# A change to a kernel

A Trainium2 kernel in raw Bass. Each change is traced through the code before it is run; then its result is given, and at the end why.

## The inputs

The reference program's inputs, by name, type and shape:

~~~text
L0_attn_X: float32 [16, 512, 128]
L0_attn_Wq: float32 [128, 128]
L0_attn_bq: float32 [128]
L0_attn_Wk: float32 [128, 128]
L0_attn_bk: float32 [128]
L0_attn_Wv: float32 [128, 128]
L0_attn_bv: float32 [128]
L0_ffn_gate_weight: float32 [8, 128]
L0_ffn_gate_bias: float32 [8]
L0_ffn_up_weights: float32 [8, 64, 128]
L0_ffn_down_weights: float32 [8, 128, 64]
L0_ffn_shared_up_weight: float32 [256, 128]
L0_ffn_shared_down_weight: float32 [128, 256]
~~~

## The kernel

This version passes the check below. Lines that stand in the diff are not repeated here, as marked.

~~~python
from contextlib import ExitStack
import concourse.bass as bass
from concourse import mybir
ALU = mybir.AluOpType
ACT = mybir.ActivationFunctionType
# ... lines 6 to 17 stand in the diff
    NB = up.shape[1]
    NX = gateT.shape[1]
    SH = NB - 4
    GROUP = NX // 2
    SCALE = float(E) ** -0.5
    S_AT = [sum(T - P * i for i in range(j)) for j in range(NT + 1)]
    with ExitStack() as ctx:
        def sb(name, shape, dt=F32):
            return ctx.enter_context(nc.sbuf_tensor(name, shape, dt))
        def pb(name, cols=512):
            return ctx.enter_context(nc.psum_tensor(name, [P, cols], F32))
        def sem(name):
            return ctx.enter_context(nc.semaphore(name))
        def row(vector):
            return vector.rearrange("(a n) -> a n", a=1)
        def column(vector):
            return vector.rearrange("(p a) -> p a", a=1)
        def tokens(tensor, k):
            return tensor[bass.ds(k, 1)].rearrange("a (t p) e -> p (a t) e", p=P)
        wq_sb, wk_sb = sb("wq_sb", [P, E]), sb("wk_sb", [P, E])
        wvr = sb("wvr", [P, E + 1])
        bq_sb, bk_sb = sb("bq_sb", [P, 1]), sb("bk_sb", [P, 1])
        bq_wide = sb("bq_wide", [P, P])
        bvr = sb("bvr", [P, E + 1])
        m_sb = sb("m_sb", [P, E])
        c_sb = sb("c_sb", [P, 1])
        gate_sb = sb("gate_sb", [P, NX])
# ... lines 45 to 54 stand in the diff
        v_sb = sb("v_sb", [P, NT, E + 1])
        vn = sb("vn", [P, NT, E])
        probsT = sb("probsT", [P, S_AT[NT]])
        neg_max, shift = sb("neg_max", [P, NT]), sb("shift", [P, NT])
# ... lines 59 to 70 stand in the diff
        one_plus = sb("one_plus", [P, NT, NX])
        score = sb("score", [P, NT, NX])
        biased = sb("biased", [P, NT, NX])
        pair_max, pair_min = sb("pair_max", [P, 2 * NT, 2]), sb("pair_min", [P, 2 * NT, 2])
        top1, low_max, high_min = sb("top1", [P, 2 * NT]), sb("low_max", [P, 2 * NT]), sb("high_min", [P, 2 * NT])
        top2 = sb("top2", [P, 2 * NT])
        group_score = sb("group_score", [P, NT, 2])
        group_mask = sb("group_mask", [P, NT, 2])
        masked = sb("masked", [P, NT, NX])
        diff = sb("diff", [P, NT, NX, NX])
        ahead = sb("ahead", [P, NT, NX, NX])
        rank = sb("rank", [P, NT, NX])
# ... lines 83 to 93 stand in the diff
        bank_h = [pb("bank_h0"), pb("bank_h1")]
        weights_in = sem("weights_in")
# ... lines 96 to 101 stand in the diff
        s_made, max_set, shift_set = sem("s_made"), sem("max_set"), sem("shift_set")
# ... lines 103 to 117 stand in the diff
                eng.wait_ge(signal, count)
        def after_alone(eng, signal, per, k, n):
            count = k * per + n
# ... lines 121 to 127 stand in the diff
            step(1, 1, 0)
            with eng.Fori(1, SEQ // 2) as turn:
                step(turn * 2, 0, turn)
                step(turn * 2 + 1, 1, turn)
            step(SEQ, 0, SEQ // 2, attention=False)
        block = ctx.enter_context(nc.Block())
        @block.sync
        def _(sp):
            sp.dma_start(wq_sb[:], Wq).then_inc(weights_in, 16)
            sp.dma_start(wk_sb[:], Wk).then_inc(weights_in, 16)
            sp.dma_start(bq_sb[:], column(bq)).then_inc(weights_in, 16)
            sp.dma_start(bk_sb[:], column(bk)).then_inc(weights_in, 16)
            sp.dma_start(xT[0][:], XT[0]).then_inc(xT_in[0], 16)
            sp.dma_start(wvr[:, 0:E], WvT).then_inc(weights_in, 16)
            sp.dma_start(bvr[:, 0:E], row(bv).to_broadcast([P, E])).then_inc(weights_in, 16)
            sp.dma_start(x_sb[0][:], tokens(X, 0)).then_inc(x_in[0], 16)
            sp.dma_start(gate_sb[:], gateT).then_inc(weights_in, 16)
            sp.dma_start(gbias[:], row(gate_bias).to_broadcast([P, NX])).then_inc(weights_in, 16)
            sp.dma_start(up_sb[:], up).then_inc(weights_in, 16)
            sp.dma_start(down_sb[:], down).then_inc(weights_in, 16)
            sp.dma_start(xT[1][:], XT[1]).then_inc(xT_in[1], 16)
            sp.dma_start(x_sb[1][:], tokens(X, 1)).then_inc(x_in[1], 16)
            def load(k, par):
                after(sp, s_made, NT, k - 2, NT)
                sp.dma_start(xT[par][:], XT[bass.ds(k, 1)].rearrange("a p t -> (a p) t")).then_inc(xT_in[par], 16)
                after(sp, y_set, 1, k - 2, 1)
                sp.dma_start(x_sb[par][:], tokens(X, k)).then_inc(x_in[par], 16)
            def store(k, par):
                after(sp, z_set, 1, k, 1)
                sp.dma_start(tokens(out, k), z_out[par][:]).then_inc(stored[par], 16)
            with sp.Fori(1, SEQ // 2) as turn:
                load(turn * 2, 0)
                store(turn * 2 - 2, 0)
                load(turn * 2 + 1, 1)
                store(turn * 2 - 1, 1)
            store(SEQ - 2, 0)
            store(SEQ - 1, 1)
            for par in range(2):
                sp.wait_ge(stored[par], 16 * (SEQ // 2))
        @block.gpsimd
        def _(pool):
# ... lines 169 to 220 stand in the diff
            act.wait_ge(setup_made, 1)
            act.mul(m_sb[:], bank_a[:, 0:E], SCALE)
            act.mul(c_sb[:], bank_a[:, E:E + 1], SCALE)
# ... lines 224 to 229 stand in the diff
                    n = T - P * j
                    after(act, shift_set, NT, k, j + 1)
                    after(act, o_made, 1, k, 0)
                    act.activation(probsT[:, S_AT[j]:S_AT[j] + n], bank_s[j % 2][:, 0:n], ACT.Exp,
# ... lines 234 to 275 stand in the diff
                    links[0] += 1
                    instruction.then_inc(route, 1)
                    after(dve, route, ROUTE, m, links[0])
                after(dve, exp_neg_set, 1, m, 1)
                link(dve.tensor_scalar(one_plus[:], exp_neg[:], 1.0, None, ALU.add))
                link(dve.reciprocal(score[:], one_plus[:]))
                link(dve.tensor_tensor(biased[:], score[:], gbias[:].unsqueeze(1).to_broadcast([P, NT, NX]), ALU.add))
                fours = biased[:].rearrange("p t (g i) -> p (t g) i", i=GROUP)
                dve.tensor_tensor(pair_max[:], fours[:, :, 0:2], fours[:, :, 2:4], ALU.max)
                link(dve.tensor_tensor(pair_min[:], fours[:, :, 0:2], fours[:, :, 2:4], ALU.min))
                dve.tensor_tensor(top1[:], pair_max[:, :, 0], pair_max[:, :, 1], ALU.max)
                dve.tensor_tensor(low_max[:], pair_max[:, :, 0], pair_max[:, :, 1], ALU.min)
                link(dve.tensor_tensor(high_min[:], pair_min[:, :, 0], pair_min[:, :, 1], ALU.max))
                link(dve.tensor_tensor(top2[:], low_max[:], high_min[:], ALU.max))
                link(dve.tensor_tensor(group_score[:].rearrange("p t g -> p (t g)"), top1[:], top2[:], ALU.add))
                dve.tensor_tensor(group_mask[:, :, 0], group_score[:, :, 0], group_score[:, :, 1], ALU.is_ge)
                link(dve.tensor_tensor(group_mask[:, :, 1], group_score[:, :, 0], group_score[:, :, 1], ALU.is_lt))
                link(dve.tensor_tensor(masked[:].rearrange("p t (g i) -> p (t g) i", i=GROUP), fours,
                                       group_mask[:].rearrange("p t g -> p (t g)").unsqueeze(2).to_broadcast([P, 2 * NT, GROUP]),
                                       ALU.mult))
                link(dve.tensor_tensor(diff[:], masked[:].unsqueeze(2).to_broadcast([P, NT, NX, NX]),
                                       masked[:].unsqueeze(3).to_broadcast([P, NT, NX, NX]), ALU.subtract))
                link(dve.tensor_tensor(ahead[:].rearrange("p t e j -> p t (e j)"), diff[:].rearrange("p t e j -> p t (e j)"),
                                       tie[:].rearrange("p e j -> p (e j)").unsqueeze(1).to_broadcast([P, NT, NX * NX]), ALU.is_ge))
                link(dve.tensor_reduce(rank[:], ahead[:], AX.X, ALU.add))
                link(dve.scalar_tensor_tensor(out=chosen[:], in0=rank[:], scalar=2.0, in1=score[:], op0=ALU.is_lt, op1=ALU.mult))
# ... lines 302 to 316 stand in the diff
                        after(dve, rootT_kept, 1, m, 1)
                        dve.scalar_tensor_tensor(out=g_sb[b % 2][:], in0=bank_h[b % 2][:], scalar=0.0, in1=rootT[:],
                                                 op0=ALU.max, op1=ALU.mult).then_inc(g_set, 1)
                def values(n, bank):
                    after(dve, v_made, 2, k, n + 1)
                    after(dve, v_scaled, 1, k, 0)
                    dve.tensor_tensor(v_sb[:, 2 * n:2 * n + 2, :], bank[:, 0:2 * (E + 1)].rearrange("p (t e) -> p t e", t=2),
                                      bvr[:].unsqueeze(1).to_broadcast([P, 2, E + 1]), ALU.add).then_inc(v_kept, 1)
                def key_shift(j):
                    after(dve, s_made, NT, k, j + 1)
                    dve.reduce_max(neg_max[:, j:j + 1], bank_s[j % 2][:, 0:T - P * j], AX.X, negate=True).then_inc(max_set, 1)
                    after(dve, max_set, NT, k, j + 1)
                    after(dve, v_kept, 2, k, j // 2 + 1)
                    dve.tensor_scalar(shift[:, j:j + 1], neg_max[:, j:j + 1], v_sb[:, j, E:E + 1], v_sb[:, j, E:E + 1],
                                      ALU.subtract, ALU.add).then_inc(shift_set, 1)
                def token_stats(seq, src, n, bn, done):
                    for t in range(NT):
                        last = dve.bn_stats(stats[n][:, t, :], src[:, t, :])
                    last.then_inc(bn, 1)
                    after_alone(dve, bn, 1, seq, 1)
# ... lines 337 to 377 stand in the diff
            pe.wait_ge(weights_in, 16 * 10)
            pe.wait_ge(bq_spread, 1)
            pe.matmul(bank_a[:, 0:E], wk_sb[:], wq_sb[:], start=True, stop=True)
            pe.matmul(bank_a[:, E:E + 1], wq_sb[:], bk_sb[:], start=True, stop=True)
# ... lines 382 to 400 stand in the diff
                        tile = 2 * n + t
                        last = pe.matmul(bank[:, t * (E + 1):(t + 1) * (E + 1)], xT[par][:, tile * P:(tile + 1) * P], wvr[:],
                                         start=True, stop=True)
                    last.then_inc(v_made, 1)
                def scores(j):
                    n = T - P * j
                    after(pe, exp_done, NT, k, j - 1)
                    pe.matmul(bank_s[j % 2][:, 0:n], wT[:, j * P:(j + 1) * P], xT[par][:, j * P:T], start=True, stop=False,
# ... lines 409 to 449 stand in the diff
                            last = pe.matmul(bank_o[:, t * E:(t + 1) * E], probsT[:, at:at + P], vn[:, j, :],
# ... lines 451 to 477 stand in the diff
    import concourse.bacc as bacc
    from concourse.bass_utils import run_bass_kernel_spmd
    a = {name: np.asarray(value) for name, value in inputs.items()}
    X = a["L0_attn_X"]
    seq, t, e = X.shape
    routed_up, routed_down = a["L0_ffn_up_weights"], a["L0_ffn_down_weights"]
    nx, width, h = routed_up.shape
    share = P // nx
    shared_up, shared_down = a["L0_ffn_shared_up_weight"], a["L0_ffn_shared_down_weight"]
    up = np.concatenate([
        shared_up.reshape(-1, P, h).transpose(2, 0, 1),
        routed_up.reshape(nx, width // share, share, h).transpose(3, 1, 0, 2).reshape(h, width // share, P)], 1)
    down = np.concatenate([
        shared_down.reshape(h, -1, P).transpose(2, 1, 0),
        routed_down.reshape(nx, h, width // share, share).transpose(0, 3, 2, 1).reshape(P, width // share, h)], 1)
    arrays = {
        "X": X, "XT": X.transpose(0, 2, 1), "Wq": a["L0_attn_Wq"], "Wk": a["L0_attn_Wk"], "WvT": a["L0_attn_Wv"].T,
        "bq": a["L0_attn_bq"], "bk": a["L0_attn_bk"], "bv": a["L0_attn_bv"], "gateT": a["L0_ffn_gate_weight"].T,
        "gate_bias": a["L0_ffn_gate_bias"], "up": up, "down": down,
    }
    arrays = {name: np.ascontiguousarray(value) for name, value in arrays.items()}
    nc = bacc.Bacc("TRN2", target_bir_lowering=False, num_devices=1)
    args = {name: nc.dram_tensor(name, value.shape, F32, kind="ExternalInput").ap() for name, value in arrays.items()}
    args["out"] = nc.dram_tensor("out", X.shape, F32, kind="ExternalOutput").ap()
    layer_program(nc, **args)
    return run_bass_kernel_spmd(nc, [arrays], core_ids=[0]).results[0]["out"]
~~~

## The check

Each version is built for the chip and then run in the instruction-level simulator with its race detector on. The run must end, and the outputs must be finite and agree with the reference within bounds. A version can fail by a data race, a semaphore race, a deadlock, NaN or inf, wrong values, a read of memory that it has not written, or a refusal by the build. The simulator fills memory that was never written with NaN and refuses most reads of bytes that still belong to an earlier tile.

## Change 1, to the kernel above

~~~diff
--- before.py
+++ after.py
@@ -6,12 +6,19 @@
 AX = mybir.AxisListType
 F32 = mybir.dt.float32
 BF16 = mybir.dt.bfloat16
+F16 = mybir.dt.float16
+I32 = mybir.dt.int32
 P = 128
 EPS_LN = 1e-5
 EPS_TOPK = 1e-20
 ROUTED_SCALE = 2.5
 MASKED = -1e30
 SMALLEST = 1.17549435e-38
+EXPONENT_BITS = 0x7F800000
+WEIGHT_FLOOR = 1e-18
+UNIT_FLOOR = 1e-30
+RMAX = bass.bass_isa.ReduceOp.max
+HI, LO = 0, 1
 def layer_program(nc, X, XT, Wq, Wk, WvT, bq, bk, bv, gateT, gate_bias, up, down, out):
     SEQ, T, E = X.shape
     NT = T // P
@@ -45,10 +52,17 @@
         gbias = sb("gbias", [P, NX])
         up_sb = sb("up_sb", [P, NB, P])
         down_sb = sb("down_sb", [P, NB, E])
+        gate_parts = sb("gate_parts", [P, 2, NX], F16)
+        up_parts = sb("up_parts", [P, 2, NB, P], F16)
+        down_parts = sb("down_parts", [P, 2, NB, E], F16)
+        largest, largest_all = sb("largest", [P, 3]), sb("largest_all", [P, 3])
+        floor2, over2 = sb("floor2", [P, 3]), sb("over2", [P, 3])
+        neg_gate_unit, up_unit2, ffn_unit = sb("neg_gate_unit", [P, 1]), sb("up_unit2", [P, 1]), sb("ffn_unit", [P, 1])
         ident = sb("ident", [P, P])
         ident16, mask16 = sb("ident16", [P, P], BF16), sb("mask16", [P, P], BF16)
         tie = sb("tie", [P, NX, NX])
-        half, minus_half = sb("half", [P, NT * NX]), sb("minus_half", [P, NT])
+        minus_half, eps_ln = sb("minus_half", [P, NT]), sb("eps_ln", [P, NT])
+        weight_floor = sb("weight_floor", [P, 1])
         x_sb = [sb(f"x_sb{i}", [P, NT, E]) for i in range(2)]
         xT = [sb(f"xT{i}", [P, T]) for i in range(2)]
         wT = sb("wT", [P, T])
@@ -59,12 +73,11 @@
         prob_sum, prob_inv = sb("prob_sum", [P, NT]), sb("prob_inv", [P, NT])
         y_sb = sb("y_sb", [P, NT, E])
         x1 = [sb(f"x1_{i}", [P, NT, E]) for i in range(2)]
-        x1T = sb("x1T", [P, T])
+        x1T = sb("x1T", [P, 2, T], F16)
         z_sb = sb("z_sb", [P, NT, E])
         z_out = [sb(f"z_out{i}", [P, NT, E]) for i in range(2)]
         stats = [sb(f"stats{i}", [P, NT, 6]) for i in range(2)]
         mean_var = [sb(f"mean_var{i}", [P, NT, 2]) for i in range(2)]
-        neg_mean = [sb(f"neg_mean{i}", [P, NT]) for i in range(2)]
         var_eps = [sb(f"var_eps{i}", [P, NT]) for i in range(2)]
         rstd = [sb(f"rstd{i}", [P, NT]) for i in range(2)]
         exp_neg = sb("exp_neg", [P, NT, NX])
@@ -83,11 +96,14 @@
         chosen = sb("chosen", [P, NT, NX])
         weight_sum, weight_den, weight_inv = sb("weight_sum", [P, NT]), sb("weight_den", [P, NT]), sb("weight_inv", [P, NT])
         weight = sb("weight", [P, NT, NX])
-        root = sb("root", [P, NT, NX])
-        root_wide = sb("root_wide", [P, NT, NX, P // NX])
+        log_weight, root_guess = sb("log_weight", [P, NT, NX]), sb("root_guess", [P, NT, NX])
+        guess2, newton = sb("guess2", [P, NT, NX]), sb("newton", [P, NT, NX])
+        guess_weight = sb("guess_weight", [P, NT, NX])
+        root = sb("root", [P, NT * NX, P // NX])
         rootT = sb("rootT", [P, T])
         g_sb = [sb(f"g_sb{i}", [P, T]) for i in range(2)]
-        r2 = [sb(f"r2_{i}", [P, T]) for i in range(3)]
+        r2_sb = [sb(f"r2_sb{i}", [P, T]) for i in range(2)]
+        r2 = [sb(f"r2_{i}", [P, 2, T], F16) for i in range(3)]
         bank_a, bank_b = pb("bank_a"), pb("bank_b")
         bank_s = [pb("bank_s0"), pb("bank_s1")]
         bank_o, bank_y = pb("bank_o"), pb("bank_y")
@@ -96,6 +112,7 @@
         x_in = [sem(f"x_in{i}") for i in range(2)]
         xT_in = [sem(f"xT_in{i}") for i in range(2)]
         stored = [sem(f"stored{i}") for i in range(2)]
+        parts_set, largest_set = sem("parts_set"), sem("largest_set")
         pool_const, bq_spread, setup_made, setup_kept = sem("pool_const"), sem("bq_spread"), sem("setup_made"), sem("setup_kept")
         w_made, w_kept = sem("w_made"), sem("w_kept")
         v_made, v_kept, v_scaled = sem("v_made"), sem("v_kept"), sem("v_scaled")
@@ -103,15 +120,18 @@
         exp_done, inv_set, o_made = sem("exp_done"), sem("inv_set"), sem("o_made")
         y_set, y_bn = sem("y_set"), sem("y_bn")
         y_stats, y_scale, x1_set = sem("y_stats"), sem("y_scale"), sem("x1_set")
-        x1T_made, x1T_kept = sem("x1T_made"), sem("x1T_kept")
+        x1T_made, x1T_hi, x1T_lo = sem("x1T_made"), sem("x1T_hi"), sem("x1T_lo")
         logits_made, exp_neg_set = sem("logits_made"), sem("exp_neg_set")
         route, weight_set = sem("route"), sem("weight_set")
-        root_set, root_spread = sem("root_set"), sem("root_spread")
+        log_set, guess_set, root_set = sem("log_set"), sem("guess_set"), sem("root_set")
         rootT_made, rootT_kept = sem("rootT_made"), sem("rootT_kept")
-        h_made, g_set, r2_set, down_done = sem("h_made"), sem("g_set"), sem("r2_set"), sem("down_done")
+        h_made, g_set, r2_square = sem("h_made"), sem("g_set"), sem("r2_square")
+        r2_hi, r2_lo, down_done = sem("r2_hi"), sem("r2_lo"), sem("down_done")
         z_sum, z_bn = sem("z_sum"), sem("z_bn")
         z_stats, z_scale, z_set = sem("z_stats"), sem("z_scale"), sem("z_set")
+        PARTS = 13
         ROUTE = 16
+        PRODUCTS = ((HI, HI), (LO, HI), (HI, LO))
         def after(eng, signal, per, k, n):
             count = k * per + n
             if not isinstance(count, int) or count > 0:
@@ -121,7 +141,7 @@
             if not isinstance(count, int):
                 count = eng.lower_val(count)
             if not isinstance(count, int) or count > 0:
-                eng.wait_ge(pool_const, 9)
+                eng.wait_ge(pool_const, 8)
                 eng.wait_ge(signal, count)
         def run(eng, step):
             step(0, 0, 0, experts=False)
@@ -169,52 +189,48 @@
             pool.memset(ident[:], 0.0).then_inc(pool_const, 1)
             pool.memset(mask16[:], 0.0).then_inc(pool_const, 1)
             pool.memset(tie[:], SMALLEST).then_inc(pool_const, 1)
-            pool.memset(half[:], 0.5).then_inc(pool_const, 1)
-            pool.memset(minus_half[:], -0.5).then_inc(pool_const, 1)
-            pool.wait_ge(pool_const, 5)
+            pool.memset(minus_half[:], -0.5)
+            pool.memset(eps_ln[:], EPS_LN).then_inc(pool_const, 1)
+            pool.wait_ge(pool_const, 4)
             pool.affine_select(out=ident[:], in_=ident[:], compare_op=ALU.not_equal, fill=1.0, base=0,
                                pattern=[[-1, P]], channel_multiplier=1).then_inc(pool_const, 1)
             pool.affine_select(out=mask16[:], in_=mask16[:], compare_op=ALU.is_ge, fill=MASKED, base=0,
                                pattern=[[1, P]], channel_multiplier=-1).then_inc(pool_const, 1)
             pool.affine_select(out=tie[:], in_=tie[:], compare_op=ALU.is_ge, fill=0.0, base=0,
                                pattern=[[-1, NX], [1, NX]], channel_multiplier=0).then_inc(pool_const, 1)
-            pool.wait_ge(pool_const, 8)
+            pool.wait_ge(pool_const, 7)
             pool.tensor_copy(ident16[:], ident[:]).then_inc(pool_const, 1)
-            def normalise(k, n, src, dst, scale_set, done):
-                pool.tensor_scalar(neg_mean[n][:], mean_var[n][:, :, 0], -1.0, 0.0, ALU.mult, ALU.add)
-                pool.tensor_scalar(var_eps[n][:], mean_var[n][:, :, 1], 1.0, EPS_LN, ALU.mult, ALU.add)\
-                    .then_inc(scale_set, 1)
+            pool.wait_ge(largest_set, 1)
+            pool.partition_all_reduce(largest_all[:], largest[:], P, RMAX).then_inc(largest_set, 1)
+            def token_scale(k, n, stats_set, scale_set, normalised):
+                after(pool, stats_set, 1, k, 1)
+                after(pool, normalised, 1, k, 0)
+                pool.tensor_tensor(var_eps[n][:], mean_var[n][:, :, 1], eps_ln[:], ALU.add).then_inc(scale_set, 1)
                 after(pool, scale_set, 2, k, 1)
                 pool.tensor_tensor(rstd[n][:], var_eps[n][:], minus_half[:], ALU.pow).then_inc(scale_set, 1)
-                after_alone(pool, scale_set, 2, k, 2)
-                for t in range(NT):
-                    last = pool.tensor_scalar(dst[:, t, :], src[:, t, :], neg_mean[n][:, t:t + 1],
-                                              rstd[n][:, t:t + 1], ALU.add, ALU.mult)
-                last.then_inc(done, 1)
             def step(k, par, half_k, attention=True, experts=True):
-                m, m_par = k - 1, 1 - par
-                m_half = half_k - 1 + par
-                if experts:
-                    after(pool, weight_set, 1, m, 1)
-                    after(pool, rootT_made, 1, m, 0)
-                    pool.tensor_tensor(root[:], weight[:], half[:].rearrange("p (t e) -> p t e", e=NX), ALU.pow)\
-                        .then_inc(root_set, 1)
-                    after_alone(pool, root_set, 1, m, 1)
-                    pool.tensor_copy(root_wide[:], root[:].unsqueeze(3).to_broadcast([P, NT, NX, P // NX]))\
-                        .then_inc(root_spread, 1)
+                m = k - 1
+                def low_part(b):
+                    after(pool, r2_hi, NB, m, b + 1)
+                    pool.tensor_tensor(r2[b % 3][:, LO], r2_sb[b % 2][:], r2[b % 3][:, HI], ALU.subtract).then_inc(r2_lo, 1)
+                if experts:
+                    low_part(0)
+                    low_part(1)
                 if attention:
                     after(pool, inv_set, 1, k, 1)
                     after(pool, v_kept, 2, k, 2)
                     after(pool, o_made, 1, k, 0)
                     pool.tensor_tensor(vn[:], v_sb[:, :, 0:E], prob_inv[:].unsqueeze(2).to_broadcast([P, NT, E]), ALU.mult)\
                         .then_inc(v_scaled, 1)
-                    after_alone(pool, y_stats, 1, k, 1)
-                    after_alone(pool, z_sum, 1, k - 2, 1)
-                    normalise(k, 0, y_sb, x1[par], y_scale, x1_set)
-                if experts:
-                    after_alone(pool, z_stats, 1, m, 1)
-                    after_alone(pool, stored[m_par], 16, m_half, 0)
-                    normalise(m, 1, z_sb, z_out[m_par], z_scale, z_set)
+                if experts:
+                    low_part(2)
+                if attention:
+                    token_scale(k, 0, y_stats, y_scale, x1_set)
+                if experts:
+                    low_part(3)
+                    low_part(4)
+                    low_part(5)
+                    token_scale(m, 1, z_stats, z_scale, z_set)
             run(pool, step)
         @block.scalar
         def _(act):
@@ -224,6 +240,7 @@
             act.mul(wvr[:, E:E + 1], bank_a[:, E + 1:E + 2], SCALE)
             act.mul(bvr[:, E:E + 1], bank_a[:, E + 2:E + 3], SCALE).then_inc(setup_kept, 1)
             act.wait_ge(setup_kept, 1)
+            act.wait_ge(parts_set, PARTS)
             def step(k, par, half_k, attention=True, experts=True):
                 m = k - 1
                 def exponentials(j):
@@ -234,42 +251,73 @@
                                    bias=shift[:, j:j + 1], accum_out=prob_sum[:, j:j + 1]).then_inc(exp_done, 1)
                 def square(b):
                     after(act, g_set, NB, m, b + 1)
+                    after(act, r2_lo, NB, m, b - 1)
+                    act.activation(r2_sb[b % 2][:], g_sb[b % 2][:], ACT.Square).then_inc(r2_square, 1)
+                    after(act, r2_square, NB, m, b + 1)
                     after(act, down_done, NB, m, b - 2)
-                    act.activation(r2[b % 3][:], g_sb[b % 2][:], ACT.Square).then_inc(r2_set, 1)
+                    act.copy(r2[b % 3][:, HI], r2_sb[b % 2][:]).then_inc(r2_hi, 1)
+                if attention:
+                    after(act, w_made, 1, k, 1)
+                    act.activation(wT[:], bank_a[:], ACT.Identity, bias=c_sb[:, 0:1]).then_inc(w_kept, 1)
                 if experts:
                     after(act, logits_made, 1, m, 1)
                     after(act, weight_set, 1, m, 0)
-                    act.activation(exp_neg[:], bank_a[:, 0:NT * NX].rearrange("p (t e) -> p t e", e=NX), ACT.Exp,
-                                   scale=-1.0).then_inc(exp_neg_set, 1)
-                if attention:
-                    after(act, w_made, 1, k, 1)
-                    act.activation(wT[:], bank_a[:], ACT.Identity, bias=c_sb[:, 0:1]).then_inc(w_kept, 1)
-                if experts:
+                    act.activation(exp_neg[:], bank_o[:, 0:NT * NX].rearrange("p (t e) -> p t e", e=NX), ACT.Exp,
+                                   scale=neg_gate_unit[:, 0:1]).then_inc(exp_neg_set, 1)
                     square(0)
+                if attention:
+                    exponentials(0)
+                if experts:
                     square(1)
                 if attention:
-                    exponentials(0)
                     exponentials(1)
-                if experts:
+                    exponentials(2)
+                    exponentials(3)
+                if experts:
+                    after(act, weight_set, 1, m, 1)
+                    act.activation(log_weight[:], weight[:], ACT.Ln, bias=weight_floor[:, 0:1]).then_inc(log_set, 1)
+                    after(act, log_set, 1, m, 1)
+                    after(act, root_set, 4, m, 0)
+                    act.activation(root_guess[:], log_weight[:], ACT.Exp, scale=-0.5).then_inc(guess_set, 1)
                     after(act, rootT_made, 1, m, 1)
                     after(act, g_set, NB, m, 0)
-                    act.copy(rootT[:], bank_b[:]).then_inc(rootT_kept, 1)
-                if attention:
-                    exponentials(2)
-                    exponentials(3)
-                if experts:
+                    act.copy(rootT[:], bank_a[:]).then_inc(rootT_kept, 1)
                     for b in range(2, NB):
                         square(b)
                 if attention:
                     after(act, x1T_made, 1, k, 1)
-                    act.copy(x1T[:], bank_b[:]).then_inc(x1T_kept, 1)
+                    act.copy(x1T[:, HI], bank_b[:]).then_inc(x1T_hi, 1)
             run(act, step)
         @block.vector
         def _(dve):
             dve.wait_ge(weights_in, 16 * 10)
             dve.tensor_copy(bq_wide[:], bq_sb[:, 0:1].to_broadcast([P, P])).then_inc(bq_spread, 1)
             dve.wait_ge(setup_kept, 1)
-            dve.wait_ge(pool_const, 9)
+            dve.wait_ge(pool_const, 8)
+            dve.memset(weight_floor[:], WEIGHT_FLOOR)
+            for n, w in enumerate((gate_sb, up_sb, down_sb)):
+                flat = w[:] if n == 0 else w[:].rearrange("p b c -> p (b c)")
+                last = dve.tensor_reduce(largest[:, n:n + 1], flat, AX.X, ALU.max, apply_absolute_value=True)
+            last.then_inc(largest_set, 1)
+            dve.wait_ge(largest_set, 2)
+            parts = [0]
+            def prepared(instruction):
+                parts[0] += 1
+                instruction.then_inc(parts_set, 1)
+                dve.wait_ge(parts_set, parts[0])
+            prepared(dve.tensor_scalar(largest[:], largest_all[:], UNIT_FLOOR, None, ALU.max))
+            prepared(dve.tensor_scalar(floor2[:].bitcast(I32), largest[:].bitcast(I32), EXPONENT_BITS, None, ALU.bitwise_and))
+            prepared(dve.reciprocal(over2[:], floor2[:]))
+            prepared(dve.tensor_scalar(over2[:], over2[:], 0.5, None, ALU.mult))
+            prepared(dve.tensor_scalar(neg_gate_unit[:], floor2[:, 0:1], -2.0, None, ALU.mult))
+            prepared(dve.tensor_tensor(up_unit2[:], floor2[:, 1:2], floor2[:, 1:2], ALU.mult))
+            prepared(dve.scalar_tensor_tensor(out=ffn_unit[:], in0=up_unit2[:], scalar=8.0, in1=floor2[:, 2:3],
+                                              op0=ALU.mult, op1=ALU.mult))
+            for n, (w, halves) in enumerate(((gate_sb, gate_parts), (up_sb, up_parts), (down_sb, down_parts))):
+                prepared(dve.tensor_scalar(halves[:, HI], w[:], over2[:, n:n + 1], None, ALU.mult))
+                prepared(dve.scalar_tensor_tensor(out=halves[:, LO], in0=w[:], scalar=over2[:, n:n + 1], in1=halves[:, HI],
+                                                  op0=ALU.mult, op1=ALU.subtract))
+            assert parts[0] == PARTS
             def router(m):
                 links = [0]
                 def link(instruction):
@@ -302,15 +350,28 @@
                 link(dve.tensor_reduce(weight_sum[:], chosen[:], AX.X, ALU.add))
                 link(dve.tensor_scalar(weight_den[:], weight_sum[:], EPS_TOPK, 1.0 / ROUTED_SCALE, ALU.add, ALU.mult))
                 link(dve.reciprocal(weight_inv[:], weight_den[:]))
-                after(dve, root_set, 1, m, 0)
                 dve.tensor_tensor(weight[:], chosen[:], weight_inv[:].unsqueeze(2).to_broadcast([P, NT, NX]), ALU.mult)\
                     .then_inc(weight_set, 1)
                 assert links[0] == ROUTE
+            def root_of_weight(m):
+                after(dve, guess_set, 1, m, 1)
+                dve.tensor_tensor(guess_weight[:], root_guess[:], weight[:], ALU.mult).then_inc(root_set, 1)
+                after(dve, root_set, 4, m, 1)
+                dve.tensor_tensor(guess2[:], guess_weight[:], root_guess[:], ALU.mult).then_inc(root_set, 1)
+                after(dve, root_set, 4, m, 2)
+                dve.tensor_scalar(newton[:], guess2[:], -0.5, 1.5, ALU.mult, ALU.add).then_inc(root_set, 1)
+                after(dve, root_set, 4, m, 3)
+                after(dve, rootT_made, 1, m, 0)
+                wide = [P, NT * NX, P // NX]
+                dve.tensor_tensor(root[:], newton[:].rearrange("p t e -> p (t e)").unsqueeze(2).to_broadcast(wide),
+                                  guess_weight[:].rearrange("p t e -> p (t e)").unsqueeze(2).to_broadcast(wide),
+                                  ALU.mult).then_inc(root_set, 1)
             def step(k, par, half_k, attention=True, experts=True):
                 m, m_par = k - 1, 1 - par
+                m_half = half_k - 1 + par
                 def gated(b):
                     after(dve, h_made, NB, m, b + 1)
-                    after(dve, r2_set, NB, m, b - 1)
+                    after(dve, r2_square, NB, m, b - 1)
                     if b < SH:
                         dve.tensor_scalar(g_sb[b % 2][:], bank_h[b % 2][:], 0.0, None, ALU.max).then_inc(g_set, 1)
                     else:
@@ -337,41 +398,58 @@
                     for t in range(NT):
                         last = dve.bn_aggr(mean_var[n][:, t, :], stats[n][:, t, :])
                     last.then_inc(done, 1)
+                def normalise(seq, src, n, dst, scale_set, done):
+                    after(dve, scale_set, 2, seq, 2)
+                    for t in range(NT):
+                        last = dve.tensor_scalar(dst[:, t, :], src[:, t, :], mean_var[n][:, t, 0:1], rstd[n][:, t:t + 1],
+                                                 ALU.subtract, ALU.mult)
+                    last.then_inc(done, 1)
                 if experts:
                     router(m)
                     gated(0)
+                if attention:
+                    key_shift(0)
+                if experts:
                     gated(1)
                 if attention:
-                    values(0, bank_b)
-                    key_shift(0)
+                    values(0, bank_a)
                     key_shift(1)
-                    values(1, bank_a)
+                    values(1, bank_b)
                     key_shift(2)
                     key_shift(3)
                 if experts:
+                    root_of_weight(m)
+                if attention:
+                    after(dve, exp_done, NT, k, NT)
+                    dve.reciprocal(prob_inv[:], prob_sum[:]).then_inc(inv_set, 1)
+                if experts:
                     gated(2)
                     gated(3)
                 if attention:
-                    after(dve, exp_done, NT, k, NT)
-                    dve.reciprocal(prob_inv[:], prob_sum[:]).then_inc(inv_set, 1)
-                if experts:
-                    gated(4)
-                if attention:
                     after(dve, o_made, 1, k, 1)
                     after(dve, x_in[par], 16, half_k, 16)
-                    after(dve, x1_set, 1, k, 0)
                     dve.tensor_tensor(y_sb[:].rearrange("p t e -> p (t e)"), bank_o[:],
                                       x_sb[par][:].rearrange("p t e -> p (t e)"), ALU.add).then_inc(y_set, 1)
                     after(dve, y_set, 1, k, 1)
                     token_stats(k, y_sb, 0, y_bn, y_stats)
                 if experts:
+                    gated(4)
+                if attention:
+                    normalise(k, y_sb, 0, x1[par], y_scale, x1_set)
+                if experts:
                     gated(5)
+                if attention:
+                    after(dve, x1T_hi, 1, k, 1)
+                    dve.tensor_tensor(x1T[:, LO], bank_b[:], x1T[:, HI], ALU.subtract).then_inc(x1T_lo, 1)
+                if experts:
                     after(dve, down_done, NB, m, NB)
-                    after(dve, z_set, 1, m, 0)
-                    dve.tensor_tensor(z_sb[:].rearrange("p t e -> p (t e)"), bank_y[:],
-                                      x1[m_par][:].rearrange("p t e -> p (t e)"), ALU.add).then_inc(z_sum, 1)
+                    dve.scalar_tensor_tensor(out=z_sb[:].rearrange("p t e -> p (t e)"), in0=bank_y[:], scalar=ffn_unit[:, 0:1],
+                                             in1=x1[m_par][:].rearrange("p t e -> p (t e)"), op0=ALU.mult, op1=ALU.add)\
+                        .then_inc(z_sum, 1)
                     after(dve, z_sum, 1, m, 1)
                     token_stats(m, z_sb, 1, z_bn, z_stats)
+                    after(dve, stored[m_par], 16, m_half, 0)
+                    normalise(m, z_sb, 1, z_out[m_par], z_scale, z_set)
             run(dve, step)
         @block.tensor
         def _(pe):
@@ -382,19 +460,25 @@
             pe.matmul(bank_a[:, E + 1:E + 2], wk_sb[:], bq_sb[:], start=True, stop=True)
             pe.matmul(bank_a[:, E + 2:E + 3], bq_wide[:], bk_sb[:], start=True, stop=True).then_inc(setup_made, 1)
             pe.wait_ge(setup_kept, 1)
-            pe.wait_ge(pool_const, 9)
+            pe.wait_ge(pool_const, 8)
             def step(k, par, half_k, attention=True, experts=True):
                 m = k - 1
                 def up_block(b):
-                    after(pe, x1T_kept, 1, m, 1)
+                    if b == 0:
+                        after(pe, x1T_lo, 1, m, 1)
                     after(pe, g_set, NB, m, b - 1)
-                    pe.matmul(bank_h[b % 2][:], up_sb[:, b, :], x1T[:], start=True, stop=True).then_inc(h_made, 1)
+                    for n, (w, x) in enumerate(PRODUCTS):
+                        last = pe.matmul(bank_h[b % 2][:], up_parts[:, w, b], x1T[:, x], start=(n == 0), stop=(n == 2))
+                    last.then_inc(h_made, 1)
                 def down_block(b):
-                    after(pe, r2_set, NB, m, b + 1)
-                    after(pe, z_sum, 1, m, 0)
-                    for t in range(NT):
-                        last = pe.matmul(bank_y[:, t * E:(t + 1) * E], r2[b % 3][:, t * P:(t + 1) * P], down_sb[:, b, :],
-                                         start=(b == 0 and t == 0), stop=(b == NB - 1), skip_group_check=True)
+                    after(pe, r2_lo, NB, m, b + 1)
+                    if b == 0:
+                        after(pe, z_sum, 1, m, 0)
+                    for t in range(NT):
+                        for n, (w, r) in enumerate(PRODUCTS):
+                            last = pe.matmul(bank_y[:, t * E:(t + 1) * E], r2[b % 3][:, r, t * P:(t + 1) * P],
+                                             down_parts[:, w, b], start=(b == 0 and t == 0 and n == 0),
+                                             stop=(b == NB - 1 and n == 2), skip_group_check=True)
                     last.then_inc(down_done, 1)
                 def values(n, bank):
                     for t in range(2):
@@ -409,41 +493,47 @@
                               skip_group_check=True)
                     pe.matmul(bank_s[j % 2][:, 0:P], ident16[:], mask16[:], start=False, stop=True,
                               skip_group_check=True).then_inc(s_made, 1)
+                def x1_transposed():
+                    after(pe, x1_set, 1, k, 1)
+                    after(pe, v_kept, 2, k, 2)
+                    for t in range(NT):
+                        last = pe.transpose(bank_b[:, t * P:(t + 1) * P], x1[par][:, t, :], ident[:])
+                    last.then_inc(x1T_made, 1)
                 if attention:
                     after(pe, xT_in[par], 16, half_k, 16)
-                    after(pe, exp_neg_set, 1, k, 0)
+                    after(pe, rootT_kept, 1, k - 1, 0)
                     pe.matmul(bank_a[:], m_sb[:], xT[par][:], start=True, stop=True).then_inc(w_made, 1)
                 if experts:
+                    after(pe, x1T_lo, 1, m, 1)
+                    after(pe, y_set, 1, m, 1)
+                    for t in range(NT):
+                        for n, (w, x) in enumerate(PRODUCTS):
+                            last = pe.matmul(bank_o[:, t * NX:(t + 1) * NX], x1T[:, x, t * P:(t + 1) * P], gate_parts[:, w],
+                                             start=(n == 0), stop=(n == 2))
+                    last.then_inc(logits_made, 1)
                     up_block(0)
-                    up_block(1)
-                if attention:
-                    after(pe, x1T_kept, 1, k, 0)
-                    values(0, bank_b)
+                if attention:
                     after(pe, w_kept, 1, k, 1)
                     scores(0)
+                if experts:
+                    up_block(1)
+                if attention:
+                    values(0, bank_a)
                     scores(1)
-                    values(1, bank_a)
-                if experts:
-                    after(pe, root_spread, 1, m, 1)
-                    if attention:
-                        after(pe, v_kept, 2, k, 1)
-                    else:
-                        after(pe, x1T_kept, 1, m, 1)
-                    for t in range(NT):
-                        last = pe.transpose(bank_b[:, t * P:(t + 1) * P], root_wide[:, t].rearrange("p e c -> p (e c)"), ident[:])
-                    last.then_inc(rootT_made, 1)
+                    after(pe, x1T_lo, 1, k, 0)
+                    values(1, bank_b)
+                    scores(2)
+                if experts:
                     down_block(0)
+                if attention:
+                    scores(3)
+                if experts:
                     down_block(1)
-                if attention:
-                    scores(2)
-                    scores(3)
-                if experts:
                     up_block(2)
-                    up_block(3)
                 if attention:
                     after(pe, v_scaled, 1, k, 1)
                     after(pe, exp_done, NT, k, NT)
-                    after(pe, y_set, 1, k, 0)
+                    after(pe, exp_neg_set, 1, k, 0)
                     for t in range(NT):
                         for j in range(t + 1):
                             at = S_AT[j] + (t - j) * P
@@ -451,27 +541,23 @@
                                              start=(j == 0), stop=(j == t))
                     last.then_inc(o_made, 1)
                 if experts:
+                    up_block(3)
+                    after(pe, root_set, 4, m, 4)
+                    if attention:
+                        after(pe, v_kept, 2, k, 1)
+                    for t in range(NT):
+                        last = pe.transpose(bank_a[:, t * P:(t + 1) * P],
+                                            root[:, t * NX:(t + 1) * NX].rearrange("p e c -> p (e c)"), ident[:])
+                    last.then_inc(rootT_made, 1)
                     down_block(2)
                     up_block(4)
                     down_block(3)
                     up_block(5)
                     down_block(4)
+                if attention:
+                    x1_transposed()
+                if experts:
                     down_block(5)
-                if attention:
-                    after(pe, x1_set, 1, k, 1)
-                    if experts:
-                        after(pe, rootT_kept, 1, m, 1)
-                    else:
-                        after(pe, v_kept, 2, k, 1)
-                    for t in range(NT):
-                        last = pe.transpose(bank_b[:, t * P:(t + 1) * P], x1[par][:, t, :], ident[:])
-                    last.then_inc(x1T_made, 1)
-                    after(pe, x1T_kept, 1, k, 1)
-                    after(pe, v_kept, 2, k, 2)
-                    for t in range(NT):
-                        last = pe.matmul(bank_a[:, t * NX:(t + 1) * NX], x1T[:, t * P:(t + 1) * P], gate_sb[:],
-                                         start=True, stop=True)
-                    last.then_inc(logits_made, 1)
             run(pe, step)
 def kernel(**inputs):
     import numpy as np
~~~

### Trace

1. The hunks in order.
   - Constants: `F16`, `I32`, `EXPONENT_BITS`, `WEIGHT_FLOOR`, `UNIT_FLOOR`, `RMAX`, `HI, LO` are added.
   - SBUF: fp16 `gate_parts`, `up_parts`, `down_parts`; scale tiles `largest` to `ffn_unit`; `eps_ln`, `weight_floor`; `half`, `neg_mean`, `root_wide` go. `x1T` and `r2` become fp16 pairs; `r2_sb` and Newton tiles are new.
   - Semaphores: `parts_set`, `largest_set` are added; `x1T_hi`, `x1T_lo`, `log_set`, `guess_set`, `r2_square`, `r2_hi`, `r2_lo` replace older ones; `pool_const` ends at 8.
   - GpSimd: constants, an all-reduce, `low_part`, `token_scale`; normalising leaves it.
   - ScalarE: `square` writes twice, `exp_neg` reads `bank_o`, Ln and Exp form the root guess, `rootT` comes from `bank_a`.
   - VectorE: preparation, `root_of_weight`, `normalise`, a new order in `step`.
   - TensorE: three products per matmul, logits in `bank_o`, new bank roles, a new order.

2. Constants on GpSimd. Increments are ident, mask16, tie, eps_ln = 4, three `affine_select` = 7, `tensor_copy` = 8. The waits say 4, 7 and 8. `minus_half` has no increment of its own; its first reader, `pow`, comes after further waits on the same engine, `scale_set` included. Nothing stalls here.

3. Preparation on VectorE. `largest` is written by three reduces, the last of which increments `largest_set` to 1. GpSimd waits for 1, reduces into `largest_all`, and makes it 2; VectorE waits for 2. Seven `prepared` calls and 2 × 3 more give 13, equal to `PARTS`. ScalarE's `act.wait_ge(parts_set, PARTS)` covers `neg_gate_unit` and also `weight_floor`, whose memset precedes on VectorE. The weights read here are covered by `dve.wait_ge(weights_in, 16 * 10)`: ten loads increment it. The AND of the exponent uses int32 views; the Trainium skill's page on DVE scalar operands states that in raw-bit mode an immediate is a raw 32-bit pattern, so a power of two comes out.

4. Scaling. The weights are multiplied by 1/(2·floor). The logits are restored by −2·floor inside the Exp. The block output carries 1/(2fu)² · 1/(2fd), and `ffn_unit` is 8·fu²·fd. The factors agree.

5. First trip on VectorE, k = 0, `attention=True, experts=False`. The new order in `step` begins, with the expert parts skipped:
   `key_shift(0)`, then `values(0, bank_a)`, `key_shift(1)`, `values(1, bank_b)`, `key_shift(2)`, `key_shift(3)`.
   The body of `key_shift` is outside every hunk, so it is as printed:
   `after(dve, s_made, NT, k, j + 1)`, a `reduce_max` that increments `max_set`, `after(dve, max_set, NT, k, j + 1)`, then `after(dve, v_kept, 2, k, j // 2 + 1)`.
   With k = 0 and j = 0 the last wait is `v_kept >= 1`. Who increments `v_kept` before that? The only increment is in VectorE's own `values`, at the end of its `tensor_tensor` into `v_sb`: `.then_inc(v_kept, 1)`. In the old order `values(0, bank_b)` stood before `key_shift(0)`, so the count was 1 by then. In the new order the first `values` call stands after `key_shift(0)` on the same engine.

6. Is there another source for `v_kept`? GpSimd waits on it and increments `v_scaled`. ScalarE increments `w_kept`, `exp_done` and others, not `v_kept`. TensorE waits for it in `x1_transposed` and before the root transposes. The left-out lines all stand in the diff, and no line there increments it either. `after` skips a wait only for a count not above 0; here the count is 1, so the wait is emitted. The semaphore is 0 at that point.

7. Does the wait get reached, or does something else stop earlier? TensorE at k = 0: `xT_in[0]` reaches 16, `rootT_kept` has count −1 and is skipped, the w matmul increments `w_made`. ScalarE writes `wT` and increments `w_kept`. TensorE runs `scores(0)`, whose `exp_done` count is −1 and is skipped, so `s_made` is 1. VectorE passes `s_made >= 1`, computes the maximum, passes `max_set >= 1`, and stops at `v_kept >= 1`. TensorE continues with `values(0, bank_a)` and `scores(1)`; `values(1, bank_b)` also goes. `scores(2)` waits for `exp_done >= 1`, which needs `shift_set >= 1` from the stopped `key_shift(0)`. ScalarE waits in `exponentials(0)` for the same. GpSimd waits for `inv_set`. No engine can move.

8. The later trips have the same form: at a middle k, `v_kept` stands at 2k when `key_shift(0)` asks for 2k + 1. At step SEQ there is no attention, so the wait is absent, but that step is never reached.

9. The rest, briefly. Bank roles: `bank_a` holds w, values(0), then the root transposes; `w_kept`, `v_kept` 2k + 1 and `rootT_kept` separate them. `bank_o` holds logits, then the attention output; `exp_neg_set` and `y_set` separate these. `bank_b` holds values(1), then the x1 transposes, separated by `v_kept` 2k + 2 and `x1T_lo`. Accumulation in `bank_o`: each t runs its start and two additions before the next t starts, so the clearing of bits over the whole bank (stated by the Trainium skill's PSUM page) harms no open group.

10. The r2 chain. `square(b)` waits `r2_lo` for b − 1 before reusing `r2_sb[b % 2]` and `down_done` for b − 2 before `r2[b % 3]`; `low_part(b)` waits `r2_hi` for b + 1. With NB = 6, b = 0 of m = 1 asks for `r2_lo >= 5` and `down_done >= 4`, both from the previous trip. No gap is seen there.

11. Weighing. The layout of fp16 parts, the counts 8 and 13 and the bank hand-overs hold as traced. The one fault is the moved call: `key_shift(0)` waits on VectorE for an increment that only a later VectorE instruction gives. It is met in step 0 on every schedule, before any output is written, and `v_sb` is never read since the wait precedes that read. The forecast is a deadlock.

Verdict before the run: it deadlocks (chance of passing: 2 in 100).

### Result

The version deadlocked.

~~~text
DeadlockException: Deadlock detected!
simulate(): machine quiescent with 32 timeline(s) still parked — deadlock:
  core 0 I-1392: parked on SemWait { wait: SyncWait { sync_type: semaphore, id: 121, ant_name: Some("exp_done"), wait_mode: sem_ge_imm, wait_value: Some(1), wait_reg: None }, receive_overhead_ns: 29 }
  core 0 I-143: parked on SemWait { wait: SyncWait { sync_type: semaphore, id: 122, ant_name: Some("inv_set"), wait_mode: sem_ge_imm, wait_value: Some(1), wait_reg: None }, receive_overhead_ns: 8 }
  core 0 I-2130: parked on SemWait { wait: SyncWait { sync_type: semaphore, id: 118, ant_name: Some("s_made"), wait_mode: sem_ge_reg, wait_value: None, wait_reg: Some("SP_tmp_77") }, receive_overhead_ns: 0 }
  core 0 I-314: parked on SemWait { wait: SyncWait { sync_type: semaphore, id: 120, ant_name: Some("shift_set"), wait_mode: sem_ge_imm, wait_value: Some(1), wait_reg: None }, receive_overhead_ns: 8 }
[cut]
~~~

## Trying a fix

Trace steps 5 to 7 found it: `key_shift(0)` waits for `v_kept` before `values(0, bank_a)` on VectorE. The parked waits `exp_done` 1, `inv_set` 1 and `shift_set` 1 follow. The message is cut; no `v_kept` line shows. The repair moves `values(0, bank_a)` ahead and keeps `gated(1)` behind `key_shift(0)`.

~~~diff
--- before.py
+++ after.py
@@ -409,9 +409,9 @@
                     gated(0)
                 if attention:
+                    values(0, bank_a)
                     key_shift(0)
                 if experts:
                     gated(1)
                 if attention:
-                    values(0, bank_a)
                     key_shift(1)
                     values(1, bank_b)
~~~

The first `values` call now raises `v_kept` to 2k + 1 before `key_shift(0)` asks for it. Its `v_made` comes from TensorE after `up_block(1)`, which needs only the earlier trip's `g_set`, so `gated(1)` standing later closes no cycle. All counts stay the same. Step 0 had hidden every expert part, so a race or wrong value in the fp16 chain could still show; the printed hand-overs appear complete. Chance of passing: 86 in 100.

The patched version passed the check.

The run confirms that the move ends the deadlock and that the expert parts hidden behind step 0 pass; the patched version was not run on a chip. It is a cure: the `v_kept` wait stays and is now met. Given up is the chance for the `reduce_max` of `key_shift(0)` to run before `values(0, bank_a)`, which TensorE issues after `up_block(1)`. The shift itself needed those values anyway.

## Why change 1 failed

The deciding rule comes from the code: one queue must not wait for an increment that only a later instruction of that queue gives. Before the change, `values(0, bank_b)` preceded `key_shift(0)` on VectorE and protected the same wait. A chip would hang too (not run): the Trainium skill's page on debugging hangs lists an unsatisfiable set of semaphore waits as a usual cause.

The trace in hindsight. The forecast was right. Steps 5 and 6 decided it, and both hold; step 7 derived the stops that followed. Step 9's "its start and two additions" fits only the logits in `bank_o`: the attention output there runs its start and t additions for each t, though each group still closes before the next starts, so the conclusion stands. Step 7 leaves out the sync queue, whose parked `s_made` wait fits `load(2)`: only two of the four increments it needs occur. Step 1's "three products per matmul" is inexact: the up, down and logit products each become three matmuls, and the other matmuls stay single. Step 11 says the layout of the fp16 parts holds "as traced", though no step traced operand layout. The failing run ends too early to test that; the patched version, run in the simulator with the rest of the change, showed no fault there.

To carry over. When calls on one engine's queue are reordered, check every semaphore that this engine both increments and waits for: the incrementing call must still stand before the first wait that counts it, starting at k = 0.
